# A change to a kernel

A Trainium2 kernel in raw Bass. Each change is traced through the code before it is run; then its result is given, and at the end why.

## The inputs

From the reference program:

~~~python
kernel_name = 'mk_early_fusion_embed_d1_tok_img768_r4_2b1ecd'
~~~

The reference program's inputs, by name, type and shape:

~~~text
x: float32 [64, 3, 224, 224]
x_txt: int32 [64, 32]
L0_tok_ln_gamma: float32 [3840]
L0_tok_ln_beta: float32 [3840]
L0_tok_W: float32 [3840, 192]
L0_tok_b: float32 [192]
L0_txt_tok_table: float32 [50257, 192]
L0_txt_pos_table: float32 [16, 192]
L0_txt_carry_W: float32 [192, 192]
L0_attn_Wqkv_w: float32 [576, 192]
L0_attn_Wqkv_b: float32 [576]
L0_attn_Wproj_w: float32 [192, 192]
L0_attn_Wproj_b: float32 [192]
L0_ffn_w1: float32 [768, 192]
L0_ffn_g1: float32 [192]
L0_ffn_w2: float32 [192, 768]
L0_ffn_g2: float32 [768]
~~~

## The kernel

This version passes the check below. Parts that the changes do not touch are left out, as marked.

~~~python
import itertools
import math
from contextlib import ExitStack
import concourse.bass as bass
from concourse import mybir
F32 = mybir.dt.float32
BF16 = mybir.dt.bfloat16
F16 = mybir.dt.float16
I32 = mybir.dt.int32
ALU = mybir.AluOpType
ACT = mybir.ActivationFunctionType
AX_X = mybir.AxisListType.X
IMAGES, CH, SIDE, PATCH = 64, 3, 224, 16
GRID = SIDE // PATCH
IMG_TOK, TXT_TOK, DIM = GRID * GRID, 32, 192
TOK = IMG_TOK + TXT_TOK
SHIFTS = 5
PATCH_DIM = PATCH * PATCH * SHIFTS * CH
HEADS, HD = 12, 16
HIDDEN = 4 * DIM
BASE = 16
ROWS_A = 8
TA = ROWS_A * GRID
TBI = IMG_TOK - TA
TB = TOK - TA
HALF = DIM // 2
GROUPS, PER = 3, 4
OFFS = PATCH // 2
LO, UP = CH * (PATCH + 2), 64
EDGE = CH * PATCH // OFFS
HI = UP + LO + EDGE
SK = TOK + TB
NCH = HIDDEN // 128
MAGIC16 = 1536.0
# ... lines 35 to 41 stand in the diff
N_W = HIDDEN * DIM
MULT = 2 * OFFS
C_F32 = 128 + 128 + MULT + 1
PAIR = 2
STEPS = HEADS // PAIR
Q_SPAN = 32768.0
C_SEL = GROUPS * TB
BLOCKS = 4
C_TRI = C_SEL + BLOCKS * TB
REST = DIM - 128
# ... lines 52 to 58 stand in the diff
    with ctx:
        def sb(name, shape, dt=F32):
# ... lines 61 to 66 stand in the diff
        w_eff = sb("w_eff", [128, OFFS, DIM + 1])
        xsq = sb("xsq", [128, OFFS, IMG_TOK])
        ssq_sb = sb("ssq_sb", [128, IMG_TOK])
        cs = sb("cs", [128, DIM])
# ... lines 71 to 73 left out
        mult, mult_root = consts[:, 256:256 + OFFS], consts[:, 256 + OFFS:256 + MULT]
# ... lines 75 to 88 left out
        roots = sb("roots", [128, (IMAGES + 3) * 4])
# ... lines 90 to 108 left out
        g1_b = sb("g1_b", [128, DIM])
        g2_b = sb("g2_b", [128, HIDDEN])
        w1t = sb("w1t", [128, 2, HIDDEN], F16)
        w2t = sb("w2t", [128, NCH, DIM], F16)
# ... lines 113 to 119 stand in the diff
        def part(base, lo, n):
            return base[:, lo:lo + n]
        W_ALL = OFFS * DIM
        wraw = [part(h_all, 12288 + i * W_ALL, W_ALL).rearrange("p (m d) -> p m d", d=DIM) for i in range(SHIFTS)]
        carryT = part(h_all, 11520, 2 * DIM).rearrange("p (c k) -> p c k", c=2)
        wqT = part(h_all, 11904, 2 * DIM).rearrange("p (c k) -> p c k", c=2)
        xsq_f = xsq[:, :, :].rearrange("p o t -> p (o t)")
        pix_f = pix[:, :, :, :].rearrange("p a o t -> p a (o t)")
        w1n = pix_f[:, 0, 0:2 * HIDDEN]
        w2n = pix_f[:, 1, 0:NCH * DIM]
        wrnd = part(xsq_f, 0, 2 * HIDDEN)
        o_f = o_sb[:, :, :].rearrange("p g k -> p (g k)")
        gam_s = part(o_f, 0, SHIFTS * OFFS).rearrange("p (s m) -> p s m", s=SHIFTS)
        beta_s = part(o_f, SHIFTS * OFFS, SHIFTS * OFFS).rearrange("p (s m) -> p s m", s=SHIFTS)
        posTr = part(o_f, 80, 256).rearrange("p (c k) -> p c k", c=2)
        posn = part(o_f, 336, DIM)
        rden_f = rden[:, :, :].rearrange("p g k -> p (g k)")
        rowb = part(rden_f, 0, DIM)
        posr = part(rden_f, 384, DIM)
        cb_f = part(probs[:, :, :, :].rearrange("p a b c -> p (a b c)"), IMAGES * TXT_TOK // 128 * DIM, C_MASK)
        probs_f = probs[:, :, :, :].rearrange("p a b c -> p (a b c)")
        N_G = IMAGES * TXT_TOK // 128
        gath = part(probs_f, 0, N_G * DIM).rearrange("p (g d) -> p g d", d=DIM)
# ... lines 143 to 162 stand in the diff
        ps_o = ps_q
        def bank16(b, n, dt):
            return ps[:, b, 0:n // 2].bitcast(dt)
        s_const = sem("constants_loaded")
# ... lines 167 to 178 left out
        s_vset = sem("vector_setup_step")
# ... lines 180 to 212 left out
        s_mt = sem("maxima_transposed")
        s_aux = sem("mask_and_maxima_copied")
        s_s2 = sem("scores_ready")
        s_p = sem("probabilities_ready")
# ... lines 217 to 234 left out
        f_g = sem("gelu_ready")
        f_ssq = sem("gelu_squares_summed")
        f_sc = sem("quantiser_scales_ready")
        f_step = sem("product_scales_ready")
        f_v2 = sem("gelu_weighted")
        f_q2 = sem("second_quantised")
# ... lines 241 to 247 stand in the diff
        PAIRS = IMAGES // 2
        XDMA = 5
        ADDS = 3
        MXR = 3
# ... lines 252 to 256 left out
        def after(eng, s, value):
            if not (isinstance(value, int) and value <= 0):
                eng.wait_ge(s, value)
        def apart(eng):
            eng.sem_inc(s_apart[eng], 1)
        def hcols(n, tile):
            return bass.ds(n * (2 * DIM) + tile * DIM, DIM)
        @block.sync
        def _(sp):
# ... lines 266 to 271 left out
            sp.dma_start(part(o_f, 0, 2 * SHIFTS * OFFS), gam_beta).then_inc(s_gam, 16)
            def load_shift(s):
                sp.dma_start(wraw[s].rearrange("p m d -> p (m d)"), shift_w[s]).then_inc(s_wsrc[s], 16)
            def load_pixels(n, par):
                base = UP * par
                buf = xpix[:, :].rearrange("p (h w) -> p h w", h=GRID)
                rows = x[bass.ds(n, 1)].rearrange("a c (h i) w -> (a c) i h w", i=PATCH)
# ... lines 279 to 284 left out
            def place_sides(m, par):
                sp.wait_ge(s_side, m + 1)
                for half, shift in ((0, 1), (1, 0)):
                    row = UP * half + LO
                    sp.dma_start(pix[row:row + EDGE, par, :, shift:IMG_TOK],
                                 side[UP * par:UP * par + CH * PATCH, half, 0:IMG_TOK - shift]).then_inc(s_place, 16)
# ... lines 291 to 305 left out
            def place_text(chunk, lo, hi):
                for k in range(4):
                    dst = h_all[TBI:TB, :].rearrange("p (g k t d) -> p g k t d", k=4, t=2, d=DIM)[:, lo:hi, k, 1, :]
                    sp.dma_start(dst, gath[32 * k:32 * k + 32, lo:hi, :]).then_inc(s_text[chunk], 16)
# ... lines 310 to 313 left out
            def turn_denominators(n):
# ... lines 315 to 320 left out
                after(sp, s_at, n)
# ... lines 322 to 328 left out
            sp.wait_ge(s_vset, TEXT)
# ... lines 330 to 344 left out
            with sp.Fori(1, PAIRS - 3) as t:
# ... lines 346 to 348 left out
            def turn_first(m, p):
                sp.wait_ge(f_q1, m + 1)
                apart(sp)
                sp.dma_start(q1T[p], q1[p], transpose=True).then_inc(f_t1[p], 16)
            def turn_second(j, p):
# ... lines 354 to 371 stand in the diff
                step_images(n, n % 2, place=n + 4 < IMAGES, load=False)
                if n == IMAGES - 4:
                    sp.wait_ge(s_front, IMAGES)
                    sp.wait_ge(s_sq, IMAGES)
                    sp.dma_start(w1n, w1_t).then_inc(s_ffw, 16)
                    sp.dma_start(w2n, w2_t).then_inc(s_ffw, 16)
            ffn_step(0, 0, mid=False, last_=False)
            ffn_step(1, 1, mid=False, last_=False)
            ffn_step(2, 0, last_=False)
            ffn_step(3, 1, last_=False)
            with sp.Fori(2, PAIRS - 1) as t:
                for b in range(2):
                    ffn_step(2 * t + b, b)
            ffn_step(IMAGES - 2, 0)
            ffn_step(IMAGES - 1, 1, new=False)
            ffn_step(IMAGES, 0, new=False)
# ... lines 388 to 394 stand in the diff
                nc.gpsimd.memset(clear, 0.0).then_inc(s_pad, 1)
            pool.wait_ge(s_idx, 64)
            for g in range(N_G):
                nc.gpsimd.indirect_dma_start(out=gath[:, g, :], out_offset=None, in_=table,
                                             in_offset=bass.IndirectOffsetOnAxis(ap=idx[:, g:g + 1], axis=0)
                                             ).then_inc(s_gath, 16)
            def sides(m, par, count):
                pool.wait_ge(s_x[par], 16 * XDMA * count)
                after(pool, s_place, 32 * m)
                rows = slice(UP * par, UP * par + CH * PATCH)
                pixels = xpix[rows, :].rearrange("p (h w) -> p h w", h=GRID)[:, :, PATCH - 1:SIDE - 1]
# ... lines 406 to 409 left out
            def add_squares(m):
                pool.wait_ge(s_sq, m + 1)
                after(pool, s_stat, m)
                for k, (out_, a, b) in enumerate(((xsq[0:HI, 0:4, :], xsq[0:HI, 0:4, :], xsq[0:HI, 4:8, :]),
                                                  (xsq[0:HI, 0:2, :], xsq[0:HI, 0:2, :], xsq[0:HI, 2:4, :]),
                                                  (ssq_sb[0:HI, :], xsq[0:HI, 0, :], xsq[0:HI, 1, :]))):
                    nc.gpsimd.tensor_tensor(out_, a, b, ALU.add).then_inc(s_ssq, 1)
# ... lines 417 to 425 left out
            def row_roots(m):
                pool.wait_ge(s_rsq, 2 * m + 2)
                after(pool, s_rms, m)
                apart(pool)
                nc.gpsimd.tensor_scalar(ln_st[:, 32:34], row_ssq[:, :], (1.0 + EPS_RMS) / DIM, EPS_LN * EPS_RMS,
                                        ALU.mult, ALU.add).then_inc(s_var2, 1)
                pool.wait_ge(s_var2, m + 1)
                nc.gpsimd.tensor_tensor(roots[:, bass.ds(m * 4, 2)], ln_st[:, 32:34], expo[:, 0:2],
                                        ALU.pow).then_inc(s_rms, 1)
            zero = pool.to_reg(0.0)
            def clear_later(n, g):
                for e in range(2):
                    pool.wait_ge(s_p, STEPS * n + 2 * g + e + 1)
# ... lines 439 to 468 left out
            with pool.Fori(1, PAIRS - 2) as t:
# ... lines 470 to 482 left out
            def ffn_step(i, b):
                after(pool, f_q2, i - 1)
                for tile, P in enumerate((TA, TB)):
                    pool.wait_ge(f_g, 2 * i + tile + 1)
                    if tile == 1:
                        pool.wait_ge(f_v2, 2 * i + 1)
                    for lo in range(0, HIDDEN, HIDDEN // 4):
                        cols = slice(lo, lo + HIDDEN // 4)
                        last = nc.gpsimd.tensor_tensor(v2[0:P, b, tile, cols], gel[0:P, b, tile, cols],
                                                       g2_b[0:P, cols], ALU.mult)
                    last.then_inc(f_v2, 1)
                pool.wait_ge(f_v2, 2 * i + 2)
                pool.wait_ge(f_ssq, 2 * i + 2)
                nc.gpsimd.tensor_tensor(roots[:, bass.ds(i * 4 + 14, 2)], gel_sum[:, b, :], expo[:, 0:2],
                                        ALU.pow).then_inc(f_r1, 1)
# ... lines 498 to 502 left out
            with pool.Fori(2, PAIRS) as t:
# ... lines 504 to 506 left out
        def _(dve):
            V = nc.vector
            steps = [0]
            def step(ins):
                steps[0] += 1
                ins.then_inc(s_vset, 1)
                dve.wait_ge(s_vset, steps[0])
            step(V.memset(ones[:, :], 1.0))
            step(V.memset(expo[:, :], -0.5))
# ... lines 516 to 522 stand in the diff
            step(V.memset(gel_sum[:, :, :], 1.0))
            step(V.memset(xnT[HALF:HALF + 1, :, :], 1.0))
            step(V.memset(vaug[:, :, :, :], 1.0))
            step(V.memset(colsum[:, :], 0.0))
# ... lines 527 to 531 left out
            step(V.tensor_copy(w_eff[:, :, DIM:DIM + 1], mult.unsqueeze(2)))
            step(V.tensor_copy(fold[:, :], consts[:, 128:128 + PER * HD]))
            dve.wait_ge(s_gam, 16)
            def add_shift(s):
                dve.wait_ge(s_wsrc[s], 16)
                for m in range(OFFS):
                    acc = w_eff[0:HI, m, 0:DIM]
                    if s == SHIFT_ORDER[0]:
                        last = V.tensor_scalar(acc, wraw[s][0:HI, m, :], gam_s[0:HI, s, m:m + 1], None, ALU.mult)
                    else:
                        last = V.scalar_tensor_tensor(acc, wraw[s][0:HI, m, :], gam_s[0:HI, s, m:m + 1], acc,
                                                      ALU.mult, ALU.add)
# ... lines 544 to 547 left out
            step(V.tensor_reduce(colsum[0:HALF + 1, 2:3], wqT[0:HALF + 1].rearrange("p c k -> p (c k)"), AX_X,
                                 ALU.add, apply_absolute_value=True))
            step(V.tensor_scalar(colsum[0:HALF, 2:3], colsum[0:HALF, 2:3], 14.0, None, ALU.mult))
            assert steps[0] == LIMIT, steps[0]
            dve.wait_ge(s_x[0], 16 * XDMA)
            dve.wait_ge(s_pad, 3)
            V.tensor_copy(pix[UP:UP + LO, 0, :, :],
                          xpix[0:LO, :].rearrange("p (t m e) -> p e m t", m=8, e=2)[:, 1]).then_inc(s_odd, 2)
            dve.wait_ge(s_tset, 1)
            step(V.tensor_scalar(isw[:, 8:9], ps[:, 7, 2:3], 1.0, None, ALU.max))
            step(V.reciprocal(isw[:, 9:10], isw[:, 8:9]))
            step(V.tensor_scalar(isw[:, 6:7], isw[:, 9:10], Q_SPAN, 64.0, ALU.mult, ALU.min))
# ... lines 560 to 563 left out
            step(V.tensor_tensor(rowb[0:1, 0:DIM], ps[0:1, 5, 256:256 + DIM], rowb[0:1, 0:DIM], ALU.add))
            assert steps[0] == ROWB, steps[0]
            step(V.reciprocal(isw[:, 8:9], isw[:, 6:7]))
            dve.wait_ge(s_tset, 2)
            step(V.tensor_tensor(posr, ps[:, 4, 0:DIM], posn, ALU.add))
            dve.wait_ge(s_gath, 16 * N_G)
            step(V.tensor_tensor(gath[:, 0:EARLY, :], gath[:, 0:EARLY, :],
                                 posr.unsqueeze(1).to_broadcast([128, EARLY, DIM]), ALU.add))
            assert steps[0] == TEXT, steps[0]
            step(V.scalar_tensor_tensor(isw[:, 7:8], isw[:, 8:9], 0.25, isw[:, 8:9], ALU.mult, ALU.mult))
            for c in range(2):
                last = V.tensor_scalar(wq_pad[0:HALF + 1, c].rearrange("p g (j e d) -> p (g j) e d", j=PER, e=2),
                                       wqT[0:HALF + 1, c, :].rearrange("p (h d) -> p h d", d=HD).unsqueeze(2)
                                       .to_broadcast([HALF + 1, HEADS, 2, HD]), isw[0:HALF + 1, 6:7], None, ALU.mult)
            step(last)
            dve.wait_ge(s_tset, 3)
            step(V.tensor_copy(cs[:, :], ps[:, 2, 0:DIM]))
            dve.wait_ge(s_tset, 4)
            step(V.tensor_copy(bw[:, :], ps[:, 5, 0:DIM]))
            assert steps[0] == V_SETUP, steps[0]
            def ffn_weights():
                dve.wait_ge(s_tset, 5)
                step(V.tensor_scalar(isw[:, 0:2], ps[:, 0, 480:482], 1.0 / N_W, 1e-5, ALU.mult, ALU.max))
                step(V.reciprocal(isw[:, 2:4], isw[:, 0:2]))
                step(V.tensor_scalar(isw[:, 4:6], isw[:, 0:2], 1.0 / 127.0, None, ALU.mult))
                for k in range(2):
                    step(V.tensor_copy(w_step[:, 2 * k:2 * k + 2], isw[:, 4 + k:5 + k].to_broadcast([128, 2])))
            def scale_weights(src, P, n, k):
                step(V.tensor_scalar(wrnd[0:P, 0:n], src, isw[0:P, k:k + 1], 1.0, ALU.mult, ALU.min))
            def round_weights(P, n, dst):
                step(V.tensor_scalar(wrnd[0:P, 0:n], wrnd[0:P, 0:n], -1.0, MAGIC32, ALU.max, ALU.add))
                step(V.tensor_scalar(dst[0:P].rearrange("p k d -> p (k d)"), wrnd[0:P, 0:n], MAGIC32, None,
                                     ALU.subtract))
            def ffn_first_scaled():
                ffn_weights()
                scale_weights(w1n, 128, 2 * HIDDEN, 2)
            links = [0, None]
            def link(ins):
                links[0] += 1
                ins.then_inc(s_vc, 1)
                dve.wait_ge(s_vc, links[1] + links[0])
            def front(m, sums_read, rows_done, before_norm):
                dve.wait_ge(s_front, m + 1)
                dve.wait_ge(s_stat, m + 1)
                for tile, P in enumerate((TA, TBI)):
                    V.tensor_scalar(front_st[0:P, tile:tile + 1], ps_tok[tile][0:P, DIM:DIM + 1],
                                    -1.0 / PATCH_DIM, None, ALU.mult)
                    last = V.tensor_scalar(front_st[0:P, 2 + tile:3 + tile], ps_stat[0:P, tile:tile + 1],
                                           1.0 / PATCH_DIM, EPS_LN, ALU.mult, ALU.add)
                last.then_inc(s_statrd, 1)
                dve.wait_ge(s_statrd, m + 1)
                link(V.tensor_tensor(front_st[:, 4:6], front_st[:, 0:2], front_st[:, 0:2], ALU.mult))
                link(V.tensor_tensor(front_st[:, 4:6], front_st[:, 2:4], front_st[:, 4:6], ALU.subtract))
                V.tensor_scalar(front_st[:, 6:8], front_st[:, 4:6], EPS_LN, None, ALU.max).then_inc(s_fvar, 1)
                for tile, P in enumerate((TA, TBI)):
                    last = V.scalar_tensor_tensor(tok_t[0:P, tile, :], cs[0:P, :], front_st[0:P, tile:tile + 1],
                                                  ps_tok[tile][0:P, 0:DIM], ALU.mult, ALU.add)
# ... lines 621 to 630 left out
                for tile, P in enumerate((TA, TB)):
                    last = V.bn_stats(ln_st[0:P, 6 * tile:6 * tile + 6], h_all[0:P, hcols(m, tile)])
# ... lines 633 to 637 left out
                V.tensor_scalar(ln_st[:, 16:18], ln_st[:, 13:16:2], EPS_LN, None, ALU.add).then_inc(s_lvar, 1)
                before_norm()
                dve.wait_ge(s_lrstd, m + 1)
                after(dve, s_xt, m)
                for tile, P in enumerate((TA, TB)):
                    last = V.tensor_scalar(xn[0:P, tile, :], h_all[0:P, hcols(m, tile)],
                                           ln_st[0:P, 12 + 2 * tile:13 + 2 * tile],
                                           ln_st[0:P, 18 + tile:19 + tile], ALU.subtract, ALU.mult)
                last.then_inc(s_xn, 1)
                assert links[0] == V_FRONT, links[0]
            def split_queries(m, b):
                dve.wait_ge(s_q, m + 1)
                V.scalar_tensor_tensor(q_mix[b][:, :, :], q_hi[b][:, :, :], low_rows, ps_q, ALU.mult,
                                       ALU.add).then_inc(s_mix, 1)
                V.tensor_tensor(q_lo[b][:, :, :], ps_q, q_hi[b][:, :, :], ALU.subtract).then_inc(s_lo, 1)
            def maxima(n, r):
                t, g0, g1 = S1_ROUNDS[r]
                k = (TA, TOK)[t]
                if r == 0:
                    after(dve, s_mt, n)
                dve.wait_ge(s_s1, MXR * n + r + 1)
                dst = nmax[0:TB, t, :].rearrange("p (j s) -> p j s", j=PER)[:, :, g0:g1]
                src = ps[0:TB, 4:4 + PER, 0:(g1 - g0) * k].rearrange("p b (g k) -> p b g k", k=k)
                V.tensor_reduce(dst, src, AX_X, ALU.max, negate=True).then_inc(s_mx, 1)
            def invert(n):
                dve.wait_ge(s_den, 16 * (n + 1))
                V.reciprocal(den_inv[:, :], den[:, :]).then_inc(s_rc, 1)
            def normalise(n):
                dve.wait_ge(s_sh, 16 * PER * (n + 1))
                after(dve, s_z, n)
                V.tensor_tensor(aT[:, :, :], o_sb[:, :, :], rden[:, :, :], ALU.mult).then_inc(s_at, 1)
            def regroup_odd(m, par, count):
# ... lines 670 to 673 left out
                V.tensor_copy(pix[UP:UP + LO, par, :, :],
                              xpix[rows, :].rearrange("p (t m e) -> p e m t", m=8, e=2)[:, 1]).then_inc(s_odd, 2)
            def add_attention(n):
                dve.wait_ge(s_z, n + 1)
                for tile, P in enumerate((TA, TB)):
                    rows = h_all[0:P, hcols(n, tile)]
                    last = V.tensor_tensor(rows, ps[0:P, 1, tile * 256:tile * 256 + DIM], rows, ALU.add)
                last.then_inc(s_h2, 1)
            def step_images(n, b, coming, prev=True, old=True, new=True, newer=True, added=None):
                def weigh():
                    if prev:
                        normalise(n - 1)
# ... lines 686 to 688 left out
                def add():
                    if prev:
                        add_attention(n - 1)
                if newer:
                    links[:] = [0, (n + 2) * V_FRONT]
                    front(n + 2, weigh, split, add)
                else:
                    weigh()
                    split()
                    add()
# ... lines 699 to 711 left out
            V.tensor_copy(pix[UP:UP + LO, 1, :, :],
                          xpix[UP:UP + LO, :].rearrange("p (t m e) -> p e m t", m=8, e=2)[:, 1]).then_inc(s_odd, 2)
            dve.wait_ge(s_text[0], 64)
            step_images(-2, 1, 2, prev=False, old=False, new=False)
            V.tensor_tensor(gath[:, EARLY:N_G, :], gath[:, EARLY:N_G, :],
                            posr.unsqueeze(1).to_broadcast([128, N_G - EARLY, DIM]), ALU.add).then_inc(s_late, 1)
# ... lines 718 to 721 left out
            with dve.Fori(1, PAIRS - 2) as t:
                for par in range(2):
                    step_images(2 * t + par, 1 - par, t + 3)
            step_images(IMAGES - 4, 1, None)
            step_images(IMAGES - 3, 0, None)
            step_images(IMAGES - 2, 1, None, newer=False, added=ffn_first_scaled)
# ... lines 728 to 733 stand in the diff
            round_weights(128, NCH * DIM, w2t)
            assert steps[0] == V_WEIGHTS, steps[0]
            F_LINKS = 5
            flinks = [0, None]
            def flink(ins):
                flinks[0] += 1
                ins.then_inc(f_vc, 1)
                dve.wait_ge(f_vc, flinks[1] + flinks[0])
# ... lines 742 to 750 stand in the diff
                        ins = V.scalar_tensor_tensor(v1[0:P, b, tile, :], h_all[0:P, hcols(m, tile)],
                                                     mean2[0:P, bass.ds(m * 2 + tile, 1)], g1_b[0:P, :],
                                                     ALU.add, ALU.mult)
                    flinks[0] += 1
                    ins.then_inc(f_vc, 1)
                if steps_:
                    weigh_steps(i - 1, 1 - b)
                if between is not None:
                    between()
                if new or mid:
# ... lines 761 to 781 stand in the diff
                    dve.wait_ge(f_sc, i + 2)
# ... lines 783 to 826 stand in the diff
            def regroup_even(m, par, count, tile):
                act.wait_ge(s_x[par], 16 * XDMA * count)
                lo, P = ((0, TA), (TA, TBI))[tile]
                if tile == 0:
                    after(act, s_front, m - 1)
                    after(act, s_sq, m - 1)
                pixels = xpix[UP * par:UP * par + LO, :].rearrange("p (t m e) -> p e m t", m=8, e=2)[:, 0]
                A(pix[0:LO, par, :, lo:lo + P], pixels[:, :, lo:lo + P], ACT.Copy).then_inc(s_pix, 1)
            def edge_squares(m, par):
# ... lines 836 to 838 left out
                after(act, s_ssq, ADDS * m)
                for o in (0, OFFS - 1):
                    A(xsq[0:HI, o, :], pix[0:HI, par, o, :], ACT.Square, scale=mult_root[0:HI, o:o + 1])
            def inner_squares(m, par):
                A(xsq[0:HI, 1:OFFS - 1, :], pix[0:HI, par, 1:OFFS - 1, :], ACT.Square,
                  scale=mult_root[0:HI, 1:2]).then_inc(s_sq, 1)
            def exps(n, g):
                act.wait_ge(s_s2, GROUPS * n + g + 1)
                after(act, s_o, GROUPS * n)
                for e in range(2):
                    A(probs[0:TB, g, 2 * e:2 * e + 2, :], ps[0:TB, 4 + 2 * e:6 + 2 * e, 0:SK], ACT.Exp,
                      scale=isw[0:TB, 7:8]).then_inc(s_p, 1)
            def copy_turned(m):
                act.wait_ge(s_xt, m + 1)
                after(act, s_qp, m)
                A(xnT[0:HALF, :, :], ps[0:HALF, 1, 0:2 * TOK].rearrange("p (c k) -> p c k", c=2),
                  ACT.Copy).then_inc(s_xts, 1)
            def copy_attended(n, lo, hi):
                act.wait_ge(s_o, GROUPS * n + hi)
                after(act, s_at, n)
                A(o_sb[:, lo:hi, :], ps_o[:, lo:hi, :], ACT.Copy).then_inc(s_oc, 1)
            def high_queries(m, b):
                act.wait_ge(s_qp, m + 1)
                A(q_hi[b][:, :, :], ps_q, ACT.Copy).then_inc(s_q, 1)
            def copy_values(m):
                act.wait_ge(s_vp, m + 1)
                after(act, s_o, GROUPS * m)
                A(vaug[0:TB, :, :, 0:HD],
                  ps[0:TB, 1, :].rearrange("p (t d) -> p t d", t=2)[:, :, 0:DIM]
                  .rearrange("p t (h d) -> p t h d", d=HD), ACT.Copy, scale=isw[0:TB, 8:9]).then_inc(s_v, 1)
            def copy_maxima(m):
                act.wait_ge(s_mt, m + 1)
                after(act, s_s2, GROUPS * m)
                A(aux[:, :], bank16(1, SK, BF16), ACT.Copy).then_inc(s_aux, 1)
            def row_means(n):
                act.wait_ge(s_h2, n + 1)
                after(act, s_rsq, 2 * n)
                apart(act)
                for tile, P in enumerate((TA, TB)):
                    A(spare[0:P, tile, :], h_all[0:P, hcols(n, tile)], ACT.Copy, scale=-1.0 / DIM,
                      accum_out=mean2[0:P, bass.ds(n * 2 + tile, 1)]).then_inc(s_mean2, 1)
            def row_squares(n):
                after(act, s_var2, n)
                for tile, P in enumerate((TA, TB)):
                    act.wait_ge(s_mean2, 2 * n + tile + 1)
                    apart(act)
                    A(spare[0:P, tile, :], h_all[0:P, hcols(n, tile)], ACT.Square,
                      bias=mean2[0:P, bass.ds(n * 2 + tile, 1)],
# ... lines 887 to 927 left out
            act.wait_ge(s_vset, V_SETUP)
# ... lines 929 to 933 left out
            with act.Fori(1, PAIRS - 2) as t:
# ... lines 935 to 938 left out
            def weight_sums():
                act.wait_ge(s_ffw, 32)
                act.wait_ge(s_ssq, ADDS * IMAGES)
                A(wrnd[:, 0:2 * HIDDEN], w1n, ACT.Abs, accum_out=colsum[:, 0:1]).then_inc(s_abs, 1)
                act.wait_ge(s_abs, 1)
                A(wrnd[:, 0:NCH * DIM], w2n, ACT.Abs, accum_out=colsum[:, 1:2]).then_inc(s_abs, 1)
            step_images(IMAGES - 2, 1, 1, None, newer=False, newest=False, then=weight_sums)
            step_images(IMAGES - 1, 0, 0, None, prev=False, new=False, newer=False, newest=False)
            A(front_st[:, 15:16], front_st[:, 14:15], ACT.Gelu)
            row_means(IMAGES - 2)
# ... lines 949 to 955 stand in the diff
            def quantise(j, b):
                act.wait_ge(f_sc, j + 4)
# ... lines 958 to 964 stand in the diff
                    quantise(i - 2, b)
                if new:
                    after(act, f_v2, 2 * i - 2)
                    act.wait_ge(f_step, i + 1)
# ... lines 969 to 976 stand in the diff
                        A(gsq[0:P, tile, 0:HIDDEN + 1], gel[0:P, b, tile, 0:HIDDEN + 1], ACT.Square,
                          scale=1 / math.sqrt(HIDDEN), accum_out=gel_sum[0:P, b, tile:tile + 1]).then_inc(f_ssq, 1)
            weight_columns()
            act.wait_ge(f_pad, 1)
            ffn_step(0, 0, mid=False)
            ffn_step(1, 1, mid=False)
# ... lines 983 to 987 left out
            with act.Fori(2, PAIRS) as t:
# ... lines 989 to 993 left out
        def _(pe):
            MM, TR = nc.tensor.matmul, nc.tensor.transpose
            def patches(m, par, first, end):
                if first == 0:
# ... lines 998 to 1000 left out
                    after(pe, s_tokrd, m)
                for i in range(first, end):
                    tile, o = i // OFFS, i % OFFS
                    lo, P = ((0, TA), (TA, TBI))[tile]
                    last = MM(ps_tok[tile][0:P, :], pix[0:HI, par, o, lo:lo + P], w_eff[0:HI, o, :],
                              start=(o == 0), stop=(o == OFFS - 1))
                if end == 2 * OFFS:
                    last.then_inc(s_front, 1)
            def beta_products(s):
                pe.wait_ge(s_wsrc[s], 16)
                for m in range(OFFS):
                    last = MM(ps[0:1, 5, 256:256 + DIM], beta_s[0:HI, s, m:m + 1], wraw[s][0:HI, m, :],
# ... lines 1013 to 1017 left out
            pe.wait_ge(s_vset, LIMIT)
            MM(ps[:, 7, 2:3], ones[:, :], colsum[:, 2:3], start=True, stop=True).then_inc(s_tset, 1)
            for c in range(2):
                last = MM(ps[:, 4, 0:DIM], posTr[0:HALF, c, :], carryT[0:HALF, c, :], start=(c == 0), stop=(c == 1))
# ... lines 1022 to 1026 left out
            for m in range(OFFS):
                last = MM(ps[:, 2, 0:DIM], ones[0:HI, :], w_eff[0:HI, m, 0:DIM], start=(m == 0), stop=(m == OFFS - 1))
            last.then_inc(s_tset, 1)
            pe.wait_ge(s_vset, ROWB)
            MM(ps[:, 5, 0:DIM], ones[0:1, :], rowb[0:1, 0:DIM], start=True, stop=True).then_inc(s_tset, 1)
            patches(0, 0, 0, 2 * OFFS)
            pe.wait_ge(s_vset, V_SETUP)
            pe.wait_ge(s_ffg, 48)
            def square_turn(m):
                pe.wait_ge(s_ssq, ADDS * (m + 1))
                for tile, (lo, P) in enumerate(((0, TA), (TA, TBI))):
                    last = MM(ps_stat[0:P, tile:tile + 1], ssq_sb[0:HI, lo:lo + P], ones[0:HI, 0:1],
                              start=True, stop=True)
                last.then_inc(s_stat, 1)
            def turn(n):
                pe.wait_ge(s_xn, n + 1)
                after(pe, s_h2, n - 2)
                for c in range(2):
                    for tile, P in enumerate((TA, TB)):
                        lo = c * TOK + tile * TA
                        last = TR(ps[0:HALF, 1, lo:lo + P], xn[0:P, tile, c * HALF:(c + 1) * HALF], ident[0:P, 0:P])
                last.then_inc(s_xt, 1)
            def queries(n):
                pe.wait_ge(s_xts, n + 1)
                after(pe, s_oc, OCS * (n - 1))
                for g in range(GROUPS):
                    for c in range(2):
                        K = HALF + 1 - c
                        last = MM(ps_q[:, g, :], wq_pad[0:K, c, g, :],
                                  xnT[0:K, c, :], start=(c == 0), stop=(c == 1))
                last.then_inc(s_qp, 1)
            def token_values(n, b, newer):
# ... lines 1059 to 1063 left out
                for tile, lo in enumerate((0, TA)):
                    for g in range(GROUPS):
                        at = tile * 256 + g * PER * HD
                        last = MM(ps[0:TB, 1, at:at + PER * HD], q_mix[b][:, g, lo:lo + TB], fold[:, :],
                                  start=True, stop=True)
                last.then_inc(s_vp, 1)
            def score_round(n, b, r):
# ... lines 1071 to 1076 left out
                lo, hi, k, first = (0, TB, TA, 0) if t == 0 else (TA, TOK, TOK, TA)
# ... lines 1078 to 1091 left out
            def turn_maxima(n):
# ... lines 1093 to 1095 left out
                for lo, P, t in ((0, TB, 1), (TB, TA, 0), (TOK, TB, 1)):
                    last = TR(dst[:, lo:lo + P], nmax[0:P, t, :], ident_b[0:P, 0:P])
                last.then_inc(s_mt, 1)
            def scores(n, b, g):
# ... lines 1100 to 1102 left out
                else:
                    pe.wait_ge(s_p, STEPS * n + 2 * g)
                for j in range(PER):
                    rows = slice(32 * j, 32 * j + 32)
                    MM(ps[0:TB, 4 + j, 0:SK], sel[rows, g, :], aux[rows, :], start=True, stop=False,
                       skip_group_check=True)
                for lo, hi, at in ((0, TOK, TB), (TA, TOK, 0)):
                    for part_ in (q_hi[b], q_lo[b]):
                        for j in range(PER):
                            rows = slice(32 * j, 32 * j + 32)
                            last = MM(ps[0:TB, 4 + j, at:at + hi - lo], part_[rows, g, lo:lo + TB],
                                      q_mix[b][rows, g, lo:hi], start=False, stop=(part_ is q_lo[b] and lo > 0),
                                      skip_group_check=True)
                last.then_inc(s_s2, 1)
            def values(n, g, new):
                pe.wait_ge(s_causal, STEPS * n + 2 * g + 2)
                if g == 0 and new:
                    pe.wait_ge(s_lo, n + 2)
                for tile, (lo, K, at, end) in enumerate(((0, TA, TB, SK), (TA, TB, 0, TB))):
                    for j in range(PER):
                        last = MM(ps_o[32 * j:32 * j + 32, g, lo:TOK], vaug[0:K, tile, PER * g + j, :],
                                  probs[0:K, g, j, at:end], start=(tile == 0), stop=(tile == 1),
                                  skip_group_check=True)
                last.then_inc(s_o, 1)
            def project(n):
                pe.wait_ge(s_at, n + 1)
                for tile, (lo, P) in enumerate(((0, TA), (TA, TB))):
                    for g in range(GROUPS):
                        last = MM(ps[0:P, 1, tile * 256:tile * 256 + DIM], aT[:, g, lo:lo + P], wp_pad[:, g, :],
# ... lines 1132 to 1134 left out
            def step_images(n, b, par, count, prev=True, old=True, new=True, newer=True, newest=True, sums=False,
                            late=False):
                def part_of_patches(first, end):
                    if newest:
                        patches(n + 3, par, first, end)
# ... lines 1140 to 1147 left out
                if sums:
                    pe.wait_ge(s_abs, 2)
                    pe.wait_ge(s_tokrd, IMAGES)
                    MM(ps[:, 0, 480:482], ones[:, :], colsum[:, 0:2], start=True, stop=True).then_inc(s_tset, 1)
# ... lines 1152 to 1181 left out
            with pe.Fori(1, PAIRS - 2) as t:
                for par in range(2):
                    step_images(2 * t + par, 1 - par, 1 - par, t + 2 + par)
            step_images(IMAGES - 4, 1, 1, PAIRS)
            step_images(IMAGES - 3, 0, 0, None, newest=False)
            step_images(IMAGES - 2, 1, 1, None, newer=False, newest=False, sums=True)
            step_images(IMAGES - 1, 0, 0, None, new=False, newer=False, newest=False, late=True)
            def weight_columns():
# ... lines 1190 to 1196 stand in the diff
                for c in range(NCH):
                    last = MM(ps[:, 0, 0:DIM], ones_h[:, :], w2t[:, c, :], start=(c == 0), stop=(c == NCH - 1))
                last.then_inc(f_wsum, 1)
# ... lines 1200 to 1209 stand in the diff
            def ffn_second(n, p, count):
                pe.wait_ge(f_t2[p], 16 * count)
                after(pe, f_y, n - 1)
                both = ps[0:TB, p, :].rearrange("p (t d) -> p t d", t=2)[:, :, 0:DIM]
                MM(both, minus[0:1, 0:TB], w2_sum[0:1, :].unsqueeze(1).to_broadcast([1, 2, DIM]),
                   start=True, stop=False, skip_group_check=True)
                for tile, P in enumerate((TA, TB)):
                    dst = ps[0:P, p, tile * 256:tile * 256 + DIM]
                    for c in range(NCH):
                        last = MM(dst, q2T[p][:, NCH * tile + c, 0:P], w2t[:, c, :],
                                  start=False, stop=(c == NCH - 1), skip_group_check=True)
                last.then_inc(f_m2, 1)
            def ffn_step(i, b, t, new=True, mid=True):
                if new:
                    ffn_first(i, b, t + 1)
                if mid:
                    ffn_second(i - 3, 1 - b, t - 1 + b)
            pe.wait_ge(s_oc, OCS * IMAGES)
            pe.wait_ge(s_p, STEPS * IMAGES)
            weight_columns()
            pe.wait_ge(f_wcol, 2)
            ffn_step(0, 0, 0, mid=False)
            project(IMAGES - 1)
            ffn_step(1, 1, 0, mid=False)
            ffn_step(2, 0, 1, mid=False)
            pe.wait_ge(s_h2, IMAGES)
            ffn_step(3, 1, 1)
            with pe.Fori(2, PAIRS) as t:
                for b in range(2):
                    ffn_step(2 * t + b, b, t)
            ffn_step(IMAGES, 0, PAIRS, new=False)
            ffn_step(IMAGES + 1, 1, PAIRS, new=False)
            ffn_step(IMAGES + 2, 0, PAIRS + 1, new=False)
def shape_constants():
# ... lines 1244 to 1257 left out
    mult = np.zeros((128, OFFS), np.float32)
    for half, col in ((0, 0), (1, PATCH + 1)):
        row = UP * half + LO
        mult[UP * half:row] = count[:, 1 + half:17 + half:2]
        mult[row:row + EDGE] = count[0:CH * PATCH, col].reshape(EDGE, OFFS)
    assert (mult[:, 1:OFFS - 1] == mult[:, 1:2]).all()
    cf[:, 256:256 + MULT] = np.concatenate([mult, np.sqrt(mult)], axis=1)
# ... lines 1265 to 1288 left out
def lay_out(inputs):
# ... lines 1290 to 1302 left out
    w1_rows = np.zeros((128, 2 * HIDDEN), np.float32)
    w1_rows[:, 0:HIDDEN] = given["L0_ffn_w1"].T[0:128]
    w1_rows[0:REST, HIDDEN:] = given["L0_ffn_w1"].T[128:DIM]
# ... lines 1306 to 1337 left out
~~~

## The check

Each version is built for the chip and then run in the instruction-level simulator with its race detector on. The run must end, and the outputs must be finite and agree with the reference within bounds. A version can fail by a data race, a semaphore race, a deadlock, NaN or inf, wrong values, a read of memory that it has not written, or a refusal by the build. The simulator fills memory that was never written with NaN and refuses most reads of bytes that still belong to an earlier tile. The race detector takes semaphore waits and drains, with what follows from them, as order. Queue order serves between TensorE's matmuls and transposes, except in the row-tile case below; on another engine it does not order a compute instruction's write after an earlier compute instruction's read, whatever the distance. It also counts as data races, when nothing orders them, two engines on one PSUM bank and 32-partition quadrant, reads included; two matmuls from different row tiles of one tiling mode into one bank and quadrant; and two Pool instructions in which different Q7 cores both read or both write the same 16 partitions, the cores being counted from each operand's start partition. A wait on an engine's compute instruction covers its earlier compute instructions. Most reads of SBUF or PSUM bytes last written under another tensor's name are refused, padding included.

## Change 1, to the kernel above

~~~diff
--- before.py
+++ after.py
@@ -35,7 +35,7 @@
 MAGIC32 = 12582912.0
 NEG = -4.0e10
 EPS_LN, EPS_RMS = 1e-5, 1e-6
-LIMIT, ROWB, TEXT, V_SETUP, V_WEIGHTS = 23, 30, 33, 37, 51
+LIMIT, ROWB, TEXT, V_SETUP, V_WEIGHTS = 22, 29, 32, 36, 52
 WIDE = HIDDEN + 4
 EARLY = 4
 RAW_ROWS = 112
@@ -52,7 +52,6 @@
 C_MASK = C_TRI + 96 + TB
 DENS = GROUPS * TOK
 SPREAD = 18
-FIRST = ((2, 4), (6, 4))
 def build(nc, x, x_txt, tok_b, table, g1, g2, shift_w, gam_beta, q_w, carry_t, pos_t, pos_rows, proj_w, w1_t, w2_t,
           cf, cb, out):
     ctx = ExitStack()
@@ -61,6 +60,7 @@
             return ctx.enter_context(nc.sbuf_tensor(name, shape, dt))
         def sem(name):
             return ctx.enter_context(nc.semaphore(name))
+        ps = ctx.enter_context(nc.psum_tensor("ps", [128, 8, 512], F32))
         h_all = sb("h_all", [128, 2 * IMAGES * DIM])
         xpix = sb("xpix", [128, GRID * SIDE])
         side = sb("side", [128, 2, IMG_TOK])
@@ -113,7 +113,7 @@
         isw = sb("isw", [128, 10])
         colsum = sb("colsum", [128, 3])
         idx = sb("idx", [128, IMAGES * TXT_TOK // 128], I32)
-        ff_st = sb("ff_st", [128, 2, 56])
+        ff_st = sb("ff_st", [128, 2, 8])
         gel_sum = sb("gel_sum", [128, 2, 2])
         w_step = sb("w_step", [128, 4])
         expo = sb("expo", [128, 4])
@@ -143,20 +143,20 @@
         gel = part(probs_f, 0, 4 * WIDE).rearrange("p (b t d) -> p b t d", b=2, t=2)
         w_eff_f = w_eff[:, :, :].rearrange("p o d -> p (o d)")
         tok_f = tok_t[:, :, :].rearrange("p t d -> p (t d)")
-        y = part(xpix, 0, 2 * DIM).rearrange("p (t d) -> p t d", t=2)
+        y = [part(xpix, at, 2 * DIM).rearrange("p (t d) -> p t d", t=2) for at in (0, 2176)]
         q1_all = part(xpix, 384, 512).bitcast(F16)
         q1 = [part(xpix, 384 + 256 * b, 256).bitcast(F16) for b in range(2)]
         q1T = [part(xpix, 896 + 256 * b, 256).bitcast(F16).rearrange("p (k r) -> p k r", r=128) for b in range(2)]
-        v1 = part(xpix, 2176, 4 * DIM).rearrange("p (b t d) -> p b t d", b=2, t=2)
+        v1 = ps[:, 6:8, 0:2 * DIM].rearrange("p b (t d) -> p b t d", t=2)
         q2 = [part(probs_f, 4 * WIDE, HIDDEN).bitcast(F16), part(w_eff_f, 0, HIDDEN).bitcast(F16)]
         q2T = [part(src, at, HIDDEN).bitcast(F16).rearrange("p (k r) -> p k r", r=128)
                for src, at in ((xpix, 1408), (w_eff_f, HIDDEN))]
         ones_h = part(tok_f, 0, 64).bitcast(F16)
         minus = part(tok_f, 64, 64).bitcast(F16)
+        peak = ps[:, 0:2, 194:214]
         w2_sum = part(tok_f, 128, DIM // 2).bitcast(F16)
         v2 = part(pix[:, :, :, :].rearrange("p a o t -> p (a o t)"), 0, 4 * HIDDEN).rearrange("p (b t d) -> p b t d", b=2, t=2)
         gsq = xsq[:, :, :].rearrange("p o t -> p (o t)")[:, 0:2 * WIDE].rearrange("p (t d) -> p t d", t=2)
-        ps = ctx.enter_context(nc.psum_tensor("ps", [128, 8, 512], F32))
         ps_tok = [ps[:, 0, 0:DIM + 1], ps[:, 0, 256:256 + DIM + 1]]
         ps_stat = ps[:, 0, 200:202]
         ps_q = ps[:, 2:4, :].rearrange("p b (s k) -> p (b s) k", s=2)[:, 0:GROUPS, 0:TOK]
@@ -241,7 +241,7 @@
         f_t2 = [sem(f"second_turned{i}") for i in range(2)]
         f_m2 = sem("ffn_ready")
         f_y = sem("rows_final")
-        f_out = sem("rows_stored")
+        f_out = [sem(f"rows_stored{i}") for i in range(2)]
         f_vc = sem("vector_chain_ffn")
         s_apart = {eng: sem(f"waits_apart_{name}") for eng, name in ((nc.vector, "vector"), (nc.gpsimd, "pool"), (nc.scalar, "scalar"), (nc.sync, "sync"))}
         block = ctx.enter_context(nc.Block())
@@ -354,18 +354,18 @@
                 sp.wait_ge(f_q2, j + 1)
                 apart(sp)
                 sp.dma_start(q2T[p], q2[p], transpose=True).then_inc(f_t2[p], 16)
-            def store(n):
+            def store(n, p):
                 sp.wait_ge(f_y, n + 1)
                 for tile, (lo, hi) in enumerate(((0, TA), (TA, TOK))):
                     sp.dma_start(out[bass.ds(n, 1), lo:hi, :].rearrange("a t d -> (a t) d"),
-                                 y[0:hi - lo, tile, :]).then_inc(f_out, 16)
+                                 y[p][0:hi - lo, tile, :]).then_inc(f_out[p], 16)
             def ffn_step(i, b, new=True, mid=True, last_=True):
                 if new:
                     turn_first(i + 1, 1 - b)
                 if mid:
                     turn_second(i - 2, b)
                 if last_:
-                    store(i - 4)
+                    store(i - 4, b)
             for n in range(IMAGES - 5, IMAGES):
                 if n == IMAGES - 1:
                     ffn_step(-1, 1, mid=False, last_=False)
@@ -388,7 +388,8 @@
             ffn_step(IMAGES + 1, 1, new=False)
             ffn_step(IMAGES + 2, 0, new=False, mid=False)
             ffn_step(IMAGES + 3, 1, new=False, mid=False)
-            sp.wait_ge(f_out, 32 * IMAGES)
+            for p in range(2):
+                sp.wait_ge(f_out[p], 32 * PAIRS)
         @block.gpsimd
         def _(pool):
             for clear in (xpix[:, :], side[:, :, :], pix[:, :, :, :]):
@@ -516,7 +517,6 @@
             step(V.memset(front_st[:, :], 1.0))
             step(V.memset(ln_st[:, :], 1.0))
             step(V.memset(ff_st[:, :, :], 1.0))
-            step(V.memset(ff_st[:, :, 49:56:2], 1e-5))
             step(V.memset(mean2[:, :], 1.0))
             step(V.memset(row_ssq[:, :], 1.0))
             step(V.memset(roots[:, :], 1.0))
@@ -728,6 +728,8 @@
             round_weights(128, 2 * HIDDEN, w1t)
             step(V.memset(ones_h, 1.0))
             step(V.memset(minus, -MAGIC16))
+            step(V.memset(peak, 1.0))
+            step(V.memset(peak[:, :, 13:20:2], 1e-5))
             step(V.memset(q1_all, -MAGIC16))
             normalise(IMAGES - 2)
             scale_weights(w2n, 128, NCH * DIM, 3)
@@ -742,9 +744,9 @@
             def weigh_steps(i, b):
                 after(dve, f_g, min(2 * i, 2 * IMAGES) if isinstance(i, int) else 2 * i)
                 after(dve, f_y, i - 3)
-                V.tensor_tensor(ff_st[:, b, 40:44], ff_st[:, b, 28:32], w_step[:, :], ALU.mult).then_inc(f_step, 1)
-            def ffn_step(i, b, new=True, mid=True, last_=True, steps_=True, between=None, skipped=0):
-                m, j, st = i + 1, i - 2, ff_st[:, b, :]
+                V.tensor_tensor(ff_st[:, b, 4:8], peak[:, b, 4:8], w_step[:, :], ALU.mult).then_inc(f_step, 1)
+            def ffn_step(i, b, half, new=True, mid=True, last_=True, steps_=True, between=None, skipped=0):
+                m, j, st, pk = i + 1, i - 2, ff_st[:, b, :], peak[:, b, :]
                 flinks[:] = [0, (i + 1) * F_LINKS - skipped]
                 if new:
                     for tile, P in enumerate((TA, TB)):
@@ -761,21 +763,21 @@
                     after(dve, f_q2, i - 3)
                 if new:
                     dve.wait_ge(f_vc, flinks[1] + flinks[0])
-                    ins = V.tensor_reduce(st[0:TB, 24:26], v1[0:TB, b, :, :], AX_X, ALU.max,
+                    ins = V.tensor_reduce(pk[0:TB, 0:2], v1[0:TB, b, :, :], AX_X, ALU.max,
                                           apply_absolute_value=True)
                 if mid:
                     for tile in range(2):
                         dve.wait_ge(f_v2, 2 * j + tile + 1)
-                        ins = V.tensor_reduce(st[0:TB, 26 + tile:27 + tile], v2[0:TB, b, tile, :], AX_X,
+                        ins = V.tensor_reduce(pk[0:TB, 2 + tile:3 + tile], v2[0:TB, b, tile, :], AX_X,
                                               ALU.max, apply_absolute_value=True)
                 if new or mid:
                     flink(ins)
                     if mid:
                         dve.wait_ge(f_r1, j + 1)
-                    flink(V.tensor_tensor(st[:, 48:56:2], roots[:, bass.ds(i * 4 + 4, 4)], st[:, 24:28], ALU.mult))
-                    flink(V.tensor_reduce(st[:, 28:32], st[:, 48:56].rearrange("p (k e) -> p k e", e=2), AX_X, ALU.max))
-                    flink(V.reciprocal(st[:, 32:36], st[:, 28:32]))
-                    V.scalar_tensor_tensor(st[:, 36:40], st[:, 32:36], 127.0, roots[:, bass.ds(i * 4 + 4, 4)],
+                    flink(V.tensor_tensor(pk[:, 12:20:2], roots[:, bass.ds(i * 4 + 4, 4)], pk[:, 0:4], ALU.mult))
+                    flink(V.tensor_reduce(pk[:, 4:8], pk[:, 12:20].rearrange("p (k e) -> p k e", e=2), AX_X, ALU.max))
+                    flink(V.reciprocal(pk[:, 8:12], pk[:, 4:8]))
+                    V.scalar_tensor_tensor(st[:, 0:4], pk[:, 8:12], 127.0, roots[:, bass.ds(i * 4 + 4, 4)],
                                            ALU.mult, ALU.mult).then_inc(f_sc, 1)
                 if new:
                     assert flinks[0] == F_LINKS
@@ -783,44 +785,45 @@
                     after(dve, f_m1, 2 * m - 2)
                     for tile in range(2):
                         ins = V.tensor_scalar(q1[1 - b][0:TB, 256 * tile:256 * tile + DIM], v1[0:TB, b, tile, :],
-                                              st[0:TB, 36 + tile:37 + tile], MAGIC16, ALU.mult, ALU.add)
+                                              st[0:TB, tile:tile + 1], MAGIC16, ALU.mult, ALU.add)
                     ins.then_inc(f_q1, 1)
                 if last_:
                     o = i - 4
                     dve.wait_ge(f_step, i)
                     dve.wait_ge(f_m2, o + 1)
-                    after(dve, f_out, 32 * o)
+                    after(dve, f_out[b], 32 * half - 64)
                     for tile, P in enumerate((TA, TB)):
-                        end = V.scalar_tensor_tensor(y[0:P, tile, :], ps[0:P, b, tile * 256:tile * 256 + DIM],
-                                                     st[0:P, 42 + tile:43 + tile], h_all[0:P, hcols(o, tile)],
+                        end = V.scalar_tensor_tensor(y[b][0:P, tile, :], ps[0:P, b, tile * 256:tile * 256 + DIM],
+                                                     st[0:P, 6 + tile:7 + tile], h_all[0:P, hcols(o, tile)],
                                                      ALU.mult, ALU.add)
                     end.then_inc(f_y, 1)
             dve.wait_ge(s_rms, 6)
             dve.wait_ge(s_mean2, 12)
-            ffn_step(-1, 1, mid=False, last_=False, steps_=False)
+            dve.wait_ge(s_p, STEPS * IMAGES)
+            ffn_step(-1, 1, 0, mid=False, last_=False, steps_=False)
             add_attention(IMAGES - 2)
             weigh_steps(-1, 1)
             invert(IMAGES - 1)
             dve.wait_ge(s_o, GROUPS * IMAGES)
             V.memset(gel[:, :, :, HIDDEN:HIDDEN + 1], math.sqrt(HIDDEN * EPS_RMS)).then_inc(f_pad, 1)
-            ffn_step(0, 0, mid=False, last_=False, steps_=False)
-            ffn_step(1, 1, mid=False, last_=False, between=lambda: normalise(IMAGES - 1))
+            ffn_step(0, 0, 0, mid=False, last_=False, steps_=False)
+            ffn_step(1, 1, 0, mid=False, last_=False, between=lambda: normalise(IMAGES - 1))
             add_attention(IMAGES - 1)
-            ffn_step(2, 0, last_=False)
-            ffn_step(3, 1, last_=False)
+            ffn_step(2, 0, 1, last_=False)
+            ffn_step(3, 1, 1, last_=False)
             dve.wait_ge(s_rms, IMAGES)
             dve.wait_ge(s_mean2, 2 * IMAGES)
-            ffn_step(4, 0)
-            ffn_step(5, 1)
+            ffn_step(4, 0, 2)
+            ffn_step(5, 1, 2)
             with dve.Fori(3, PAIRS - 1) as t:
                 for b in range(2):
-                    ffn_step(2 * t + b, b)
-            ffn_step(IMAGES - 2, 0)
-            ffn_step(IMAGES - 1, 1, new=False)
-            ffn_step(IMAGES, 0, new=False, skipped=1)
-            ffn_step(IMAGES + 1, 1, new=False, skipped=2)
-            ffn_step(IMAGES + 2, 0, new=False, mid=False)
-            ffn_step(IMAGES + 3, 1, new=False, mid=False, steps_=False)
+                    ffn_step(2 * t + b, b, t)
+            ffn_step(IMAGES - 2, 0, PAIRS - 1)
+            ffn_step(IMAGES - 1, 1, PAIRS - 1, new=False)
+            ffn_step(IMAGES, 0, PAIRS, new=False, skipped=1)
+            ffn_step(IMAGES + 1, 1, PAIRS, new=False, skipped=2)
+            ffn_step(IMAGES + 2, 0, PAIRS + 1, new=False, mid=False)
+            ffn_step(IMAGES + 3, 1, PAIRS + 1, new=False, mid=False, steps_=False)
         @block.scalar
         def _(act):
             A = nc.scalar.activation
@@ -949,7 +952,7 @@
             row_squares(IMAGES - 2)
             def weight_columns():
                 act.wait_ge(f_wsum, 1)
-                A(w1t[REST:REST + 1, 1, :].rearrange("p (c d) -> p c d", c=2), ps[REST:REST + 1, 6:8, 0:HIDDEN // 2],
+                A(w1t[REST:REST + 1, 1, :].rearrange("p (c d) -> p c d", c=2), ps[REST:REST + 1, 2:4, 0:HIDDEN // 2],
                   ACT.Copy).then_inc(f_wcol, 1)
                 act.wait_ge(f_wsum, 2)
                 A(w2_sum[0:1, :], ps[0:1, 0, 0:DIM], ACT.Copy).then_inc(f_wcol, 1)
@@ -958,7 +961,7 @@
                 after(act, f_m2, j - 1)
                 for tile in range(2):
                     ins = A(q2[b][0:TB, HIDDEN * tile:HIDDEN * (tile + 1)], v2[0:TB, b, tile, :], ACT.Copy,
-                            bias=MAGIC16, scale=ff_st[0:TB, b, 38 + tile:39 + tile])
+                            bias=MAGIC16, scale=ff_st[0:TB, b, 2 + tile:3 + tile])
                 ins.then_inc(f_q2, 1)
             def ffn_step(i, b, new=True, mid=True):
                 if mid:
@@ -969,8 +972,8 @@
                     for tile, P in enumerate((TA, TB)):
                         act.wait_ge(f_m1, 2 * i + tile + 1)
                         A(gel[0:P, b, tile, 0:HIDDEN].rearrange("p (c d) -> p c d", c=2),
-                          ps[0:P, FIRST[b][tile]:FIRST[b][tile] + 2, 0:HIDDEN // 2], ACT.Gelu,
-                          scale=ff_st[0:P, 1 - b, 40 + tile:41 + tile]).then_inc(f_g, 1)
+                          ps[0:P, 2 + 2 * tile:4 + 2 * tile, 0:HIDDEN // 2], ACT.Gelu,
+                          scale=ff_st[0:P, 1 - b, 4 + tile:5 + tile]).then_inc(f_g, 1)
                     after(act, f_r1, i - 1)
                     for tile, P in enumerate((TA, TB)):
                         act.wait_ge(f_g, 2 * i + tile + 1)
@@ -1190,7 +1193,7 @@
                 pe.wait_ge(s_vset, V_WEIGHTS)
                 for half in range(2):
                     for c, K in enumerate((128, REST)):
-                        last = MM(ps[:, 6 + half, 0:HIDDEN // 2], ones_h[0:K, :],
+                        last = MM(ps[:, 2 + half, 0:HIDDEN // 2], ones_h[0:K, :],
                                   w1t[0:K, c, half * (HIDDEN // 2):(half + 1) * (HIDDEN // 2)],
                                   start=(c == 0), stop=(c == 1))
                 last.then_inc(f_wsum, 1)
@@ -1200,10 +1203,10 @@
             def ffn_first(n, p, count):
                 pe.wait_ge(f_t1[p], 16 * count)
                 for tile, P in enumerate((TA, TB)):
-                    after(pe, f_g, 2 * n - 2 + 2 * tile)
+                    after(pe, f_g, 2 * n - 1 + tile)
                     for half in range(2):
                         for c, K in enumerate((128, REST + 1)):
-                            last = MM(ps[0:P, FIRST[p][tile] + half, 0:HIDDEN // 2], q1T[p][0:K, 2 * tile + c, 0:P],
+                            last = MM(ps[0:P, 2 + 2 * tile + half, 0:HIDDEN // 2], q1T[p][0:K, 2 * tile + c, 0:P],
                                       w1t[0:K, c, half * (HIDDEN // 2):(half + 1) * (HIDDEN // 2)],
                                       start=(c == 0), stop=(c == 1))
                     last.then_inc(f_m1, 1)
~~~

### Trace

1. The hunks, in order.
- Constants: LIMIT, ROWB, TEXT and V_SETUP fall by 1; V_WEIGHTS goes 51 to 52. `FIRST` is removed.
- `ps` is declared earlier; `ff_st` shrinks to [128, 2, 8].
- `y` becomes two buffers in `xpix`, at 0 and 2176. `v1` moves to PSUM banks 6 and 7. `peak` is PSUM banks 0 and 1, columns 194:214.
- `f_out` becomes two semaphores; `store(n, p)` and the final waits follow.
- VectorE: one setup memset is removed, two memsets of `peak` are added, statistics move to `pk`, `half` is added, and so is a wait on `s_p`.
- ScalarE: `weight_columns` reads banks 2:4; scale columns are renumbered; the Gelu reads banks 2+2·tile.
- TensorE: `weight_columns` writes banks 2 and 3; `ffn_first` writes banks 2 to 5, with a new `f_g` count.

2. Step counts. One `step` is removed before LIMIT: 22, 29, 32, 36. Two are added before the V_WEIGHTS assert: 51 − 1 + 2 = 52. The asserts agree with the constants.

3. Legality. All VectorE writes to `v1` and `peak` are F32, which PSUM accepts. The Trainium skill, "PSUM — Partial Sum Buffer", allows VectorE at most one tensor input from PSUM. The product `roots × pk[:, 0:4]`, the reduces, the reciprocal and `peak × w_step` each have at most one. The final `scalar_tensor_tensor` has `ps` as one input, with the scalar and `h_all` in SBUF. Pool touches `v2`, `gel`, `g2_b`, `gel_sum` and `roots`, none in PSUM. Every new operand is within the rule.

4. Columns. `ffn_second` writes columns 0:192 and 256:448 of bank p. `peak` occupies 194:214, so these bytes are disjoint. `pk[:, 12:20:2]` writes 12, 14, 16, 18 and the 1e-5 floor sits at 13, 15, 17, 19. Old columns 36:40 map to 0:4 and 40:44 to 4:8, so the ScalarE indices 2+tile and 4+tile and the VectorE index 6+tile are consistent. The values line up, but the check counts any two engines on one bank and quadrant, whatever the columns.

5. Does `V.memset(peak, 1.0)` meet another engine on bank 1? It spans all 128 partitions of banks 0 and 1. Before it, VectorE has run `step_images(62, 1, None, newer=False, added=ffn_first_scaled)`, which holds `add_attention(61)` (waits `s_z` ≥ 62) and `ffn_weights` (waits `s_tset` ≥ 5). `normalise(62)` comes after the memsets. TensorE's last `step_images(63, ..., new=False, late=True)` and ScalarE's last step have bodies that are left out. The bank 1 users `turn`, `token_values` and `turn_maxima` for image 63 belong to earlier steps, and `project(62)` waits `s_at` ≥ 63, which follows the memsets. Bank 0's matmul at 480:482 is covered by `s_tset` ≥ 5. The printed lines show no conflict at this point.

6. Does `ffn_step(-1, 1, 0, ...)` meet `project(62)`? With b = 1, `pk` is bank 1. VectorE order is: `normalise(62)` raises `s_at` to 63, then the `w2t` steps, then the waits `s_rms` ≥ 6, `s_mean2` ≥ 12, `s_p` ≥ 384, then `ffn_step(-1)` writes `pk[0:TB, 0:2]`, `pk[:, 12:20:2]`, `pk[:, 4:8]` and `pk[:, 8:12]`, and only then `add_attention(62)` waits `s_z` ≥ 63.
- `project(62)` waits `s_at` ≥ 63 and writes `ps[0:P, 1, 0:192]` and `256:448`, partitions 0 to 115.
- It is not among TensorE's printed tail lines, where only `project(IMAGES - 1)` stands, so it lies in the last `step_images`; its place there is left out.
- Inside `ffn_step(-1)` the waits are `after(dve, f_q2, -4)`, which is skipped, VectorE's own `f_vc`, and one left-out line. `s_p` ≥ 384 orders after `scores(63, g=2)`, and it covers `project(62)` only if that precedes those scores on TensorE.
- No printed TensorE wait holds `project(62)` until after `f_sc` or `f_q1`. This race is possible but rests on an unseen position.

7. Bank 0 in `weight_columns`. TensorE waits `s_vset` ≥ 52, writes banks 2 and 3, then writes `ps[:, 0, 0:DIM]` on 128 partitions and raises `f_wsum` to 2. ScalarE then reads `ps[0:1, 0, 0:DIM]`. VectorE's `ffn_step(0, 0, 0, steps_=False)` uses `pk` in bank 0.
- VectorE's waits before it: `s_z` ≥ 63, `weigh_steps(-1, 1)` with `f_g` at −2 and `f_y` at −4 (both skipped), `s_den` ≥ 1024, `s_o` ≥ 192.
- TensorE reaches `weight_columns` after `s_oc` ≥ OCS·64 and `s_p` ≥ 384. `s_o` ≥ 192 is raised by `values(63, 2)`, and `s_oc` follows it through ScalarE, so `s_o` comes before the bank 0 matmuls. `s_den` comes from a DMA of image 63's denominators, and no printed line ties it to `f_wsum`.
- Inside `ffn_step(0)` the waits before the reduce into `pk[0:TB, 0:2]` are `f_vc` and a skipped `f_q2`. Nothing on VectorE waits on `f_wsum` or `f_wcol`.
- In the other direction, the last `s_vset` increment precedes `ffn_step(-1)`, so TensorE's wait on 52 does not cover `ffn_step(0)`.
- VectorE's writes to bank 0 are therefore unordered against the TensorE writes and the ScalarE read there. In the passing version these statistics sat in SBUF, so no such wait was needed, and the diff adds none.

8. `project(63)` on bank 1. `ffn_step(1, 1, 0, between=normalise(63))` raises `s_at` to 64 inside `between`, then writes `pk` in bank 1. `project(63)` waits only on `s_at` ≥ 64 and writes bank 1. `add_attention(63)`, with `s_z` ≥ 64, comes after the step. `weigh_steps(0, 0)` skips its waits. VectorE's own increment of `s_at` releases TensorE, VectorE writes `pk` after it, and the two share the bank: a second race, visible entirely in printed lines.

9. Steady state. VectorE step i uses bank b for `pk` before it waits `f_m2` ≥ i − 3. `ffn_second(i − 4)` runs in TensorE step i − 1 and writes bank b. For i = 10, `pk` needs `f_q2` ≥ 7 and `weigh_steps(9)` needs `f_g` ≥ 18. That orders after `ffn_first(8)` only, while `ffn_second(6)` follows `ffn_first(9)`. The same conflict recurs on every trip.

10. Remaining places.
- `after(pe, f_g, 2n − 1 + tile)`: for n = 1 it waits 1 and 2, the Gelus of image 0 that read the same banks. That line closes the reuse.
- `v1` in banks 6 and 7: the exps read banks 4 to 7, and the new `s_p` ≥ 384 wait precedes the first write.
- `f_out[b]` ≥ 32·half − 64: at i = 4 it is 0. At i = 6 it is 32, the store of image 0 from `y[0]`. At i = 67, half = 33 gives 992, the 31 earlier odd images. The final total is 32·32 = 1024, which matches.

11. Weighing. The build should accept the kernel, and counts and indices agree. The fault is `peak` sharing banks 0 and 1 with matmul outputs. Step 6 is possible and earliest. Steps 7, 8 and 9 lack an ordering wait in the printed code, with step 8 certain on any schedule. The forecast is a PSUM bank conflict reported as a data race at the start of the feed-forward phase.

Verdict before the run: it fails with a data race (chance of passing: 4 in 100).

### Result

The version failed with a data race.

~~~text
PsumBankConflict: PSUM bank conflict (core 0): DVE WRITE(ps) and the earlier PE WRITE(ps) both use PSUM bank 1, partitions 0-31, and nothing orders them: the earlier instruction is PE instruction #12693 and engine DVE is only synchronized with PE instructions through #12690.
Prior Instruction I-4749 :  PE Matmult out=[dt.bfloat16@ps_set+1252:[[8192, 128], [1, 116]]] in=[dt.bfloat16@ident_b_set:[[128, 116], [1, 116]], dt.bfloat16@nmax_set+128:[[256, 116], [1, 128]]] start_tensor_calc=True stop_tensor_calc=True is_transpose=True tile_size=(128, 128) tile_position=(0, 0)  update:S[maxima_transposed]++1
Current Instruction I-1757 : DVE Memset wait:S[vector_setup_step]>=46 out=[dt.float32@ps_set+194:[[4096, 128], [512, 2], [1, 20]]] mode=Const constant=1065353216  update:S[vector_setup_step]++1
~~~

## Trying a fix

VectorE's `V.memset(peak, 1.0)` (I-1757, waiting `vector_setup_step` >= 46) writes bank 1. TensorE's transpose in `turn_maxima` (I-4749, raising `maxima_transposed`) wrote that bank and is TensorE instruction #12693, while VectorE is synchronized only through #12690. Step 5 found no conflict there. The line that sets it off is `peak = ps[:, 0:2, 194:214]`. Waiting before the memset would leave the sharing of steps 7, 8 and 9, where `weight_columns`, `project` and `ffn_second` use banks 0 and 1. A repair needs banks that only VectorE uses in this phase: 6 and 7, where `v1` ends at column 384. Their scores and exps end with `s_p` >= `STEPS * IMAGES`, so that wait must precede the `peak` memsets too.

~~~diff
--- before.py
+++ after.py
@@ -154,5 +154,5 @@
         ones_h = part(tok_f, 0, 64).bitcast(F16)
         minus = part(tok_f, 64, 64).bitcast(F16)
-        peak = ps[:, 0:2, 194:214]
+        peak = ps[:, 6:8, 2 * DIM:2 * DIM + 20]
         w2_sum = part(tok_f, 128, DIM // 2).bitcast(F16)
         v2 = part(pix[:, :, :, :].rearrange("p a o t -> p (a o t)"), 0, 4 * HIDDEN).rearrange("p (b t d) -> p b t d", b=2, t=2)
@@ -729,10 +729,11 @@
             step(V.memset(ones_h, 1.0))
             step(V.memset(minus, -MAGIC16))
-            step(V.memset(peak, 1.0))
-            step(V.memset(peak[:, :, 13:20:2], 1e-5))
             step(V.memset(q1_all, -MAGIC16))
             normalise(IMAGES - 2)
             scale_weights(w2n, 128, NCH * DIM, 3)
             round_weights(128, NCH * DIM, w2t)
+            dve.wait_ge(s_p, STEPS * IMAGES)
+            step(V.memset(peak, 1.0))
+            step(V.memset(peak[:, :, 13:20:2], 1e-5))
             assert steps[0] == V_WEIGHTS, steps[0]
             F_LINKS = 5
@@ -800,5 +801,4 @@
             dve.wait_ge(s_rms, 6)
             dve.wait_ge(s_mean2, 12)
-            dve.wait_ge(s_p, STEPS * IMAGES)
             ffn_step(-1, 1, 0, mid=False, last_=False, steps_=False)
             add_attention(IMAGES - 2)
~~~

Columns 384:404 lie past `v1` and inside each bank, and after the last exps only VectorE touches banks 6 and 7. ScalarE reads its scales from `ff_st` in SBUF. Two steps move but none is added, so `V_WEIGHTS` stays 52. The wait now also delays that count; TensorE's `weight_columns` already needs the same `s_p`, so a deadlock would need a left-out dependence. Stale finite scores in unused `v1` rows are the other risk. A pass is likely. Chance of passing: 83 in 100.

The patched version passed the check.

The patched version passes, and the patch cures the fault: `peak` leaves banks 0 and 1 but stays in PSUM, in banks 6 and 7, which TensorE last wrote for the scores. That nothing else touches those banks after the last exps rests in part on bodies that are left out. The try's "A repair needs banks that only VectorE uses in this phase" is too strict: `peak` could also have gone back to SBUF, or stayed in banks 0 and 1 with a wait for each conflicting pair. The run shows that the stale `v1` rows did no harm and that the unchanged `V_WEIGHTS` holds, for this check alone; it was not run on a chip. Given up is the early start of the two memsets, though `weight_columns` already needed that `s_p` count. No hunk was tested alone. The printed code shows no further place to mend.

## Why change 1 failed

The rule comes from the message and from the Trainium skill, "PSUM — Partial Sum Buffer": two engines must be kept apart by bank and quadrant, whatever the columns. The earlier passing kernel kept these statistics in SBUF, in `ff_st`.

On a chip (not run), the page states that an overlap in time raises `PSUM_COLLISION` and mostly drops the VectorE write.

The trace in hindsight. The race was reached through other pairs: step 4 stated the bank rule and step 11 blamed `peak`, but the reported pair was cleared. Step 5 is false: "show no conflict at this point". It rested on left-out bodies and a guess that `turn_maxima` for image 63 belongs "to earlier steps"; no printed VectorE wait asks `s_mt` ≥ 64. Step 11's "Step 6 is possible and earliest" is false: the first memset of `peak` comes before `ffn_step(-1, 1, 0, ...)`. Step 6 rested on an unseen position of `project(62)` and stays open. Its "one left-out line" is false: the kernel and the diff together print the whole of VectorE's `ffn_step`. The pairs of steps 7 to 9 recount correctly, though the message does not report them. The patched version has none of these, since `peak` leaves banks 0 and 1.

To carry over. When VectorE scratch moves into spare columns of a PSUM bank, list every TensorE and ScalarE access to that bank in the same quadrants. For each new access, the initialising memset first, find the wait that orders it after the other engine's earlier accesses, and the wait that holds the other engine's later accesses until it is done.
